# A change to a kernel

A Trainium2 kernel in Tile for eight cores. Each change is traced through the code before it is run; then its result is given, and at the end why.

## The inputs

From the reference program:

~~~python
kernel_name = 'mk_adj_ffn_d1_adj_r2_e4d03a'
~~~

The reference program's inputs, by name, type and shape, before any split over the cores:

~~~text
x: bfloat16 [16, 512, 256]
adj: bfloat16 [16, 512, 512]
L0_gnn_W1: bfloat16 [512, 256]
L0_gnn_b1: bfloat16 [512]
L0_gnn_gamma: bfloat16 [512]
L0_gnn_beta: bfloat16 [512]
L0_gnn_W2: bfloat16 [256, 512]
L0_gnn_b2: bfloat16 [256]
L0_ffn_weight: bfloat16 [256, 256]
~~~

## The kernel

This version passes the check below.

~~~python
import concourse.bass as bass
from concourse import mybir
from concourse.libnrt import PhysicalAddress, get_dma_mask_from_physical, logical_to_physical_core_id
BF = mybir.dt.bfloat16
F32 = mybir.dt.float32
ALU = mybir.AluOpType
ACT = mybir.ActivationFunctionType
AX = mybir.AxisListType
ET = mybir.EngineType
PSUM = bass.MemoryType.PSUM
GROUPS = [list(range(8))]
EPS = 1e-5
FMAX = 448.0
SPLIT = 2.0 ** 20
GRID = 1.5 * 2.0 ** 14
FLT_MIN = 1.1754944e-38
def input_shard_spec():
    ax = ("core_a", "core_b", "hbm")
    return {"x": (ax, None, None), "adj": (ax, None, None)}
def kernel(tc, ins, outs):
    nc = tc.nc
    out = outs[0]
    x, adj = ins["x"], ins["adj"]
    V, A, G, T = nc.vector, nc.scalar, nc.gpsimd, nc.tensor
    with (
        tc.tile_pool(name="const", bufs=1) as cp,
        tc.tile_pool(name="work", bufs=1) as wp,
        tc.tile_pool(name="ps", bufs=6, space=PSUM) as ps,
        tc.tile_pool(name="ps2", bufs=2, space=PSUM) as ps2,
    ):
        def ct(shape, dt, name):
            return cp.tile(shape, dt, name=name)
        def two(shape, dt, name):
            return [wp.tile(shape, dt, name=f"{name}{b}") for b in range(2)]
        def big(shape, dt, name):
            return ps.tile(shape, dt, tag="big", name=name)
        def misc(shape, dt, name):
            return ps2.tile(shape, dt, tag="misc", name=name)
        aT = two([128, 4, 512], BF, "aT")
        x_sb = two([128, 4, 256], BF, "x")
        wf_sb = ct([128, 2, 256], BF, "wf")
        rows = ct([12, 128], BF, "rows")
        b2_bc = ct([128, 256], BF, "b2bc")
        identf = ct([128, 128], F32, "identf")
        ident = ct([128, 128], BF, "ident")
        ones = ct([128, 128], BF, "ones")
        onesf = ct([1, 128], F32, "onesf")
        meanw = ct([128, 128], BF, "meanw")
        epst = ct([128, 1], F32, "epst")
        W1T = ct([128, 2, 512], BF, "W1T")
        W2T = ct([128, 4, 256], BF, "W2T")
        W2g = ct([128, 4, 257], BF, "W2g")
        gw = ct([128, 4, 256], BF, "gw")
        colb = ct([128, 4], BF, "colb")
        cols = ct([128, 12], F32, "cols")
        bW2 = ct([128, 256], F32, "bW2")
        wq = ct([128, 512], BF, "wq")
        osw = ct([128, 1], F32, "osw")
        HT = [[wp.tile([128, 512], BF, name=f"HT{b}{k}") for k in range(4)] for b in range(2)]
        HB = [[wp.tile([128, 512], BF, name=f"HB{b}{k}") for k in range(4)] for b in range(2)]
        S = [[wp.tile([128, 512], BF, name=f"S{b}{k}") for k in range(4)] for b in range(2)]
        uT = [[wp.tile([128, 512], BF, name=f"uT{b}{k}") for k in range(2)] for b in range(2)]
        hT = [[wp.tile([128, 512], BF, name=f"hT{b}{k}") for k in range(4)] for b in range(2)]
        hq = [[wp.tile([128, 512], BF, name=f"hq{b}{k}") for k in range(4)] for b in range(2)]
        xw = [[wp.tile([128, 512], BF, name=f"xw{b}{k}") for k in range(2)] for b in range(2)]
        x1 = [[wp.tile([128, 256], F32, name=f"x1{b}{k}") for k in range(4)] for b in range(2)]
        x2 = [[wp.tile([128, 512], F32, name=f"x2{b}{k}") for k in range(2)] for b in range(2)]
        xn = two([128, 4, 256], BF, "xn")
        xr = two([128, 4, 256], F32, "xr")
        xb = two([128, 4, 256], F32, "xb")
        cnt = two([128, 4], F32, "cnt")
        be = [two([128, 2], F32, f"be{b}") for b in range(2)]
        dr = two([128, 4], F32, "dr")
        Dn = two([128, 4], F32, "Dn")
        Dnb = two([128, 512], F32, "Dnb")
        st1 = two([128, 4, 6], F32, "st1")
        mv1 = two([128, 4, 2], F32, "mv1")
        sd1 = two([128, 4], F32, "sd1")
        rs1 = two([128, 4], F32, "rs1")
        hs = two([128, 4], F32, "hs")
        hv = two([128, 4], F32, "hv")
        sdh = two([128, 4], F32, "sdh")
        rsh = two([128, 4], F32, "rsh")
        Dh = two([128, 4], BF, "Dh")
        s2 = two([128, 4], F32, "s2")
        vs2 = two([128, 4], F32, "vs2")
        sd2 = two([128, 4], F32, "sd2")
        r2 = two([128, 4], F32, "r2")
        nb2 = two([128, 4], F32, "nb2")
        rmax = two([128, 4], F32, "rmax")
        lmx = wp.tile([128, 9], F32, name="lmx")
        eng = {ET.PE, ET.DVE, ET.Activation, ET.Pool, ET.SP}
        def ht_v(b, k):
            V.tensor_scalar(HT[b][k][:], aT[b][:, k, :], 0.0, 0.0, op0=ALU.not_equal, op1=ALU.add, accum_out=cnt[b][:, k:k + 1])
        def be1_v(b, h):
            V.tensor_scalar(be[b][h][:], cnt[b][:, 2 * h:2 * h + 2], 1.0, None, op0=ALU.max)
        def be2_v(b, h):
            V.reciprocal(be[b][h][:], be[b][h][:])
        def hb_g(b, k):
            G.tensor_scalar(HB[b][k][:], HT[b][k][:], be[b][k // 2][:, k % 2:k % 2 + 1], None, op0=ALU.mult)
        def hb_a(b, k):
            A.mul(HB[b][k][:], HT[b][k][:], be[b][k // 2][:, k % 2:k % 2 + 1])
        def hb_v(b, k):
            V.tensor_scalar(HB[b][k][:], HT[b][k][:], be[b][k // 2][:, k % 2:k % 2 + 1], None, op0=ALU.mult)
        pds = [None, None]
        def pd_mm(b):
            pds[b] = misc([128, 4], F32, f"pd{b}")
            for t in range(4):
                for k in range(4):
                    T.matmul(pds[b][:, t:t + 1], HT[b][k][:, t * 128:(t + 1) * 128], aT[b][:, k, 0:1],
                             start=(k == 0), stop=(k == 3))
        def dn1_v(b):
            V.tensor_scalar(dr[b][:], pds[b][:], FLT_MIN, None, op0=ALU.max)
        def dn2_v(b):
            V.reciprocal(dr[b][:], dr[b][:])
        def dn3_v(b):
            V.scalar_tensor_tensor(Dn[b][:], pds[b][:], 0.0, dr[b][:], op0=ALU.is_gt, op1=ALU.mult)
        def dn4_v(b):
            V.tensor_copy(Dh[b][:], Dn[b][:])
        def pb_mm(b):
            pb = big([128, 512], F32, f"pb{b}")
            for t in range(4):
                T.matmul(pb[:, t * 128:(t + 1) * 128], Dh[b][:, t:t + 1].to_broadcast([128, 128]), ident[:], start=True, stop=True)
            A.copy(Dnb[b][:], pb[:])
        pss = [None, None]
        def s_alloc(b):
            pss[b] = [big([128, 512], F32, f"pS{b}{i}") for i in range(4)]
        def s_mm(b, k, last):
            for i in range(4):
                T.matmul(pss[b][i][:, i * 128:], HB[b][k][:, i * 128:(i + 1) * 128], HT[b][k][:, i * 128:], start=(k == 0), stop=last)
        def s_ev(b):
            for i in range(4):
                A.copy(S[b][i][:, i * 128:], pss[b][i][:, i * 128:])
        def s_tr(b):
            p = big([128, 768], BF, f"pST{b}")
            for i in range(3):
                for j in range(i + 1, 4):
                    o = (0, 0, 128, 384)[j] + i * 128
                    T.transpose(p[:, o:o + 128], S[b][i][:, j * 128:(j + 1) * 128], ident[:])
            for j in range(1, 4):
                o = (0, 0, 128, 384)[j]
                A.copy(S[b][j][:, 0:j * 128], p[:, o:o + j * 128])
        def bn_v(b, t):
            V.bn_stats(st1[b][:, t, :], x_sb[b][:, t, :])
        def bna_v(b):
            for t in range(4):
                V.bn_aggr(mv1[b][:, t, :], st1[b][:, t, :])
        def ln1_sd(b):
            A.activation(sd1[b][:], mv1[b][:, :, 1], ACT.Sqrt, bias=epst[:])
        def rs1_v(b):
            V.reciprocal(rs1[b][:], sd1[b][:])
        def xn_v(b, t):
            V.tensor_scalar(xn[b][:, t, :], x_sb[b][:, t, :], mv1[b][:, t, 0:1], rs1[b][:, t:t + 1],
                            op0=ALU.subtract, op1=ALU.mult)
        def residual(b):
            G.tensor_tensor(xr[b][:], xb[b][:], xn[b][:], op=ALU.add)
        def xplus(b):
            G.tensor_tensor(xb[b][:], x_sb[b][:], b2_bc[:].unsqueeze(1).to_broadcast([128, 4, 256]), op=ALU.add)
        pcs = []
        def rows_mm():
            pcs.append(misc([128, 12], BF, "pc"))
            T.transpose(pcs[0][:], rows[:], ident[0:12, 0:12])
        def gw_a():
            for k in range(4):
                A.mul(gw[:, k, :], W2T[:, k, :], cols[:, 4 + k:5 + k])
        pms = []
        def pm_mm():
            pm = big([128, 2, 256], F32, "pm")
            pms.append(pm)
            for k in range(4):
                T.matmul(pm[:, 0, :], meanw[:], gw[:, k, :], start=(k == 0), stop=(k == 3))
            for k in range(4):
                T.matmul(pm[:, 1, :], colb[:, k:k + 1].to_broadcast([128, 128]), W2T[:, k, :], start=(k == 0), stop=(k == 3))
            A.copy(bW2[:], pm[:, 1, :])
        def w2g_v():
            V.tensor_tensor(W2g[:, :, 0:256], gw[:], pms[0][:, 0, :].unsqueeze(1).to_broadcast([128, 4, 256]), op=ALU.subtract)
        wm = ct([128, 1], F32, "wm")
        wm1 = ct([1, 1], F32, "wm1")
        ws = ct([128, 1], F32, "ws")
        ws17 = ct([128, 1], F32, "ws17")
        wqc = ct([128, 512], BF, "wqc")
        wqd = ct([128, 512], BF, "wqd")
        wv = ct([128, 512], F32, "wv")
        wm2 = ct([128, 2], F32, "wm2")
        def wffn_a(k):
            V.tensor_reduce(wm2[:, k:k + 1], wf_sb[:, k, :], axis=AX.X, op=ALU.max, apply_absolute_value=True)
        def wffn_b():
            pwf = misc([1, 128], F32, "wfr")
            T.transpose(pwf[:], wm[:], identf[:])
            V.tensor_reduce(wm1[:], pwf[:], axis=AX.X, op=ALU.max)
        def wffn_c():
            pb = misc([128, 1], F32, "wfb")
            T.matmul(pb[:], onesf[:], wm1[:], start=True, stop=True)
            V.tensor_scalar(osw[:], pb[:], 1e-12, 1.0 / FMAX, op0=ALU.max, op1=ALU.mult)
            V.reciprocal(ws[:], osw[:])
        wflat = wf_sb[:].rearrange("p k o -> p (k o)")
        def wffn_d():
            V.tensor_scalar(ws17[:], ws[:], 17.0, None, op0=ALU.mult)
            V.tensor_scalar(osw[:], osw[:], 1.0 / FMAX, None, op0=ALU.mult)
        def wffn_e():
            A.activation(wqc[:], wflat, ACT.Copy, scale=ws17[:])
            A.activation(wv[:], wflat, ACT.Copy, scale=ws[:])
            G.tensor_tensor(wqd[:], wv[:], wqc[:], op=ALU.subtract)
            G.tensor_tensor(wqd[:], wqd[:], wqc[:], op=ALU.add)
        def wffn_f():
            G.tensor_scalar(wq[:], wqd[:], GRID, GRID, op0=ALU.add, op1=ALU.subtract)
        pus = [[None, None], [None, None]]
        def u_mm(b, dt):
            p = big([128, 512], F32, f"pu{b}{dt}")
            pus[b][dt] = p
            for i in range(4):
                T.matmul(p[:], xn[b][:, i, dt * 128:(dt + 1) * 128], S[b][i][:], start=(i == 0), stop=(i == 3))
        def u_v(b, dt):
            V.tensor_tensor(uT[b][dt][:], pus[b][dt][:], Dnb[b][:], op=ALU.mult)
        def conv_h(b, k):
            p = big([128, 512], F32, f"ph{b}{k}")
            for dt in range(2):
                T.matmul(p[:], W1T[:, dt, k * 128:(k + 1) * 128], uT[b][dt][:], start=(dt == 0), stop=(dt == 1))
            A.activation(hT[b][k][:], p[:], ACT.Relu, bias=cols[:, k:k + 1])
        def h_sq(b, k, e):
            e.tensor_tensor(hq[b][k][:], hT[b][k][:], hT[b][k][:], op=ALU.mult)
        pxs = [None, None]
        def x_mm(b, t2):
            if b == 0:
                pxs[0] = pxs[0] or []
                for t in (2 * t2, 2 * t2 + 1):
                    p = big([128, 257], F32, f"px0{t}")
                    pxs[0].append(p)
                    for k in range(4):
                        T.matmul(p[:], hT[0][k][:, t * 128:(t + 1) * 128], W2g[:, k, :], start=(k == 0), stop=(k == 3))
                return
            p = big([128, 2, 256], F32, f"px{b}{t2}")
            pxs[b] = (pxs[b] or []) + [p]
            for j in range(2):
                t = 2 * t2 + j
                for k in range(4):
                    T.matmul(p[:, j, :], hT[b][k][:, t * 128:(t + 1) * 128], W2g[:, k, 0:256], start=(k == 0), stop=(k == 3))
        def x_ps(b, t):
            return pxs[0][t][:, 0:256] if b == 0 else pxs[1][t // 2][:, t % 2, :]
        psts = [None, None]
        def pst_mm(b):
            psts[b] = misc([128, 4, 2], F32, f"pst{b}")
            for t in range(4):
                for c, src in enumerate((hT, hq)):
                    if b == 0 and c == 0:
                        continue
                    for k in range(4):
                        T.matmul(psts[b][:, t, c:c + 1], src[b][k][:, t * 128:(t + 1) * 128], meanw[:, 0:1],
                                 start=(k == 0), stop=(k == 3))
        def hs_v(b):
            if b == 0:
                for t in range(4):
                    V.tensor_copy(hs[0][:, t:t + 1], pxs[0][t][:, 256:257])
            else:
                V.tensor_copy(hs[b][:], psts[b][:, :, 0])
            V.scalar_tensor_tensor(hv[b][:], hs[b][:], -1.0, hs[b][:], op0=ALU.mult, op1=ALU.mult)
            V.scalar_tensor_tensor(hv[b][:], psts[b][:, :, 1], EPS, hv[b][:], op0=ALU.add, op1=ALU.add)
            V.tensor_scalar(hv[b][:], hv[b][:], EPS, None, op0=ALU.max)
        def sdh_a(b):
            A.activation(sdh[b][:], hv[b][:], ACT.Sqrt)
        def rsh_v(b):
            V.reciprocal(rsh[b][:], sdh[b][:])
        def xw_v(b, t):
            V.scalar_tensor_tensor(xw[b][t // 2][:, (t % 2) * 256:(t % 2 + 1) * 256], x_ps(b, t),
                                   rsh[b][:, t:t + 1], bW2[:], op0=ALU.mult, op1=ALU.add)
        xt = [wp.tile([128, 256], F32, name=f"xt{t}") for t in range(4)]
        def xw_ag(b, t):
            A.mul(xt[t][:], x_ps(b, t), rsh[b][:, t:t + 1])
            G.tensor_tensor(xw[b][t // 2][:, (t % 2) * 256:(t % 2 + 1) * 256], xt[t][:], bW2[:], op=ALU.add)
        pys = [None, None]
        def y_mm(b, head):
            pys[b] = [big([128, 2, 256], F32, f"py{b}{t2}") for t2 in range(2)]
            def one(t, i, start, stop):
                T.matmul(pys[b][t // 2][:, t % 2, :], S[b][i][:, t * 128:(t + 1) * 128],
                         xw[b][i // 2][:, (i % 2) * 256:(i % 2 + 1) * 256], start=start, stop=stop)
            for i in range(head):
                for t in range(4):
                    one(t, i, i == 0 and t % 2 == 0, False)
            for t in range(4):
                for i in range(head, 4):
                    one(t, i, i == 0, i == 3 and (head == 0 or t % 2 == 1))
        jks = two([128, 4, 256], F32, "jk")
        def x1_v(b, t):
            V.scalar_tensor_tensor(x1[b][t][:], pys[b][t // 2][:, t % 2, :], Dn[b][:, t:t + 1], xr[b][:, t, :], op0=ALU.mult,
                                   op1=ALU.add, accum_out=s2[b][:, t:t + 1])
        def sq_a(b, t):
            A.activation(jks[b][:, t, :], x1[b][t][:], ACT.Square, bias=s2[b][:, t:t + 1], scale=-256.0,
                         accum_out=vs2[b][:, t:t + 1])
        def rmax_v(b, t, n=1):
            V.tensor_reduce(rmax[b][:, t:t + n], jks[b][:, t:t + n, :], axis=AX.X, op=ALU.max)
        def var_v(b, e=V):
            e.tensor_scalar(vs2[b][:], vs2[b][:], 2.0 ** -24, EPS, op0=ALU.mult, op1=ALU.add)
        def lmx_v(b):
            V.scalar_tensor_tensor(lmx[:, 4 * b:4 * b + 4], rmax[b][:], 2.0 ** -16, r2[b][:], op0=ALU.mult, op1=ALU.mult)
        def r2_v(b):
            V.reciprocal(r2[b][:], vs2[b][:])
        def rs4_v(b):
            V.reciprocal(rs4[b][:], sd2[b][:])
        def sd2_a(b):
            A.activation(sd2[b][:], vs2[b][:], ACT.Sqrt, scale=1.0 / (FMAX * SPLIT) ** 2)
        def nb_v(b):
            V.scalar_tensor_tensor(nb2[b][:], s2[b][:], -1.0 / 256, rs4[b][:], op0=ALU.mult, op1=ALU.mult)
        def x2_a(b, t):
            A.activation(x2[b][t // 2][:, (t % 2) * 256:(t % 2 + 1) * 256], x1[b][t][:], ACT.Identity,
                         bias=nb2[b][:, t:t + 1], scale=rs4[b][:, t:t + 1])
        rs4 = two([128, 4], F32, "rs4")
        mx = wp.tile([16, 1], F32, name="mx")
        mine = wp.tile([16, 1], F32, name="mine")
        junk = ct([128, 1], F32, "junk")
        warm = ct([128, 512], BF, "warm")
        with tc.manual_schedule(engines=eng):
            xv = [x[b].rearrange("(t p) d -> p t d", t=4) for b in range(2)]
            nc.sync.dma_start_transpose(out=aT[0][:, 0:2, :], in_=adj[0][:, 0:256])
            nc.sync.dma_start_transpose(out=aT[0][:, 2:4, :], in_=adj[0][:, 256:512])
            nc.sync.dma_start_transpose(out=aT[1][:, 0:2, :], in_=adj[1][:, 0:256])
            nc.sync.dma_start_transpose(out=aT[1][:, 2:4, :], in_=adj[1][:, 256:512])
            nc.sync.dma_start(out=x_sb[0][:], in_=xv[0])
            nc.sync.dma_start_transpose(out=W1T[:], in_=ins["L0_gnn_W1"][:, :])
            nc.sync.dma_start_transpose(out=W2T[:], in_=ins["L0_gnn_W2"][:, :])
            nc.sync.dma_start(out=x_sb[1][:], in_=xv[1])
            nc.sync.dma_start(out=b2_bc[:], in_=ins["L0_gnn_b2"][:].unsqueeze(0).to_broadcast([128, 256]))
            nc.sync.dma_start(out=wf_sb[:], in_=ins["L0_ffn_weight"].rearrange("(k p) d -> p k d", p=128))
            G.memset(ident[:], 0.0)
            G.affine_select(out=ident[:], in_=ident[:], compare_op=ALU.not_equal, fill=1.0, base=0,
                            pattern=[[-1, 128]], channel_multiplier=1)
            V.memset(epst[:], EPS)
            V.memset(warm[:], 0.0)
            V.memset(ones[:], 1.0)
            V.memset(meanw[:], 1.0 / 512.0)
            V.memset(onesf[:], 1.0)
            V.memset(W2g[:, :, 256:257], 1.0 / 512.0)
            V.memset(lmx[:, 8:9], 1e-24)
            A.activation(junk[:], epst[:], ACT.Sqrt)
            for j, n in enumerate(["L0_gnn_b1", "L0_gnn_gamma", "L0_gnn_beta"]):
                nc.scalar.dma_start(out=rows[4 * j:4 * j + 4, :], in_=ins[n][:].rearrange("(k p) -> k p", p=128))
            V.tensor_copy(identf[:], ident[:])
            pwarm = big([128, 512], F32, "pwarm")
            for _ in range(8):
                T.matmul(pwarm[:], warm[:, 0:128], warm[:], start=True, stop=True)
            ht_v(0, 0)
            ht_v(0, 1)
            be1_v(0, 0)
            be2_v(0, 0)
            hb_a(0, 1)
            hb_v(0, 0)
            ht_v(0, 2)
            ht_v(0, 3)
            be1_v(0, 1)
            be2_v(0, 1)
            hb_a(0, 3)
            hb_v(0, 2)
            s_alloc(0)
            for k in range(4):
                s_mm(0, k, k == 3)
            s_ev(0)
            pd_mm(0)
            rows_mm()
            ht_v(1, 0)
            ht_v(1, 1)
            ht_v(1, 2)
            be1_v(1, 0)
            ht_v(1, 3)
            be2_v(1, 0)
            hb_a(1, 1)
            be1_v(1, 1)
            hb_v(1, 0)
            be2_v(1, 1)
            hb_a(1, 3)
            dn1_v(0)
            hb_v(1, 2)
            dn2_v(0)
            bn_v(0, 0)
            dn3_v(0)
            bn_v(0, 1)
            dn4_v(0)
            bn_v(0, 2)
            bn_v(0, 3)
            bna_v(0)
            s_alloc(1)
            s_mm(1, 0, False)
            s_tr(0)
            s_mm(1, 2, False)
            s_mm(1, 1, False)
            ln1_sd(0)
            pb_mm(0)
            s_mm(1, 3, True)
            s_ev(1)
            V.tensor_copy(cols[:], pcs[0][:])
            gw_a()
            xplus(0)
            rs1_v(0)
            for t in range(4):
                xn_v(0, t)
            residual(0)
            xplus(1)
            V.tensor_copy(colb[:], cols[:, 8:12])
            bn_v(1, 0)
            u_mm(0, 0)
            pd_mm(1)
            s_tr(1)
            wffn_a(0)
            u_v(0, 0)
            u_mm(0, 1)
            bn_v(1, 1)
            wffn_a(1)
            u_v(0, 1)
            V.tensor_tensor(wm[:], wm2[:, 0:1], wm2[:, 1:2], op=ALU.max)
            bn_v(1, 2)
            bn_v(1, 3)
            bna_v(1)
            ln1_sd(1)
            dn1_v(1)
            pm_mm()
            dn2_v(1)
            conv_h(0, 0)
            wffn_b()
            for k in range(1, 4):
                conv_h(0, k)
            dn3_v(1)
            rs1_v(1)
            dn4_v(1)
            pb_mm(1)
            for t in range(4):
                xn_v(1, t)
            w2g_v()
            h_sq(0, 0, G)
            h_sq(0, 1, V)
            h_sq(0, 2, G)
            h_sq(0, 3, V)
            wffn_c()
            wffn_d()
            residual(1)
            wffn_e()
            u_mm(1, 0)
            u_v(1, 0)
            u_mm(1, 1)
            u_v(1, 1)
            x_mm(0, 0)
            pst_mm(0)
            x_mm(0, 1)
            hs_v(0)
            sdh_a(0)
            rsh_v(0)
            for t in range(4):
                xw_v(0, t)
            conv_h(1, 0)
            conv_h(1, 1)
            conv_h(1, 2)
            conv_h(1, 3)
            h_sq(1, 0, G)
            h_sq(1, 1, V)
            h_sq(1, 2, G)
            h_sq(1, 3, V)
            wffn_f()
            y_mm(0, 0)
            pst_mm(1)
            x_mm(1, 0)
            x_mm(1, 1)
            for t in range(4):
                x1_v(0, t)
            sq_a(0, 0)
            sq_a(0, 1)
            sq_a(0, 2)
            hs_v(1)
            sdh_a(1)
            sq_a(0, 3)
            rsh_v(1)
            xw_v(1, 0)
            xw_v(1, 1)
            xw_ag(1, 2)
            xw_ag(1, 3)
            rmax_v(0, 0, 4)
            var_v(0)
            sd2_a(0)
            r2_v(0)
            rs4_v(0)
            lmx_v(0)
            nb_v(0)
            y_mm(1, 2)
            for t in range(4):
                x1_v(1, t)
                sq_a(1, t)
            rmax_v(1, 0)
            rmax_v(1, 1)
            rmax_v(1, 2)
            var_v(1)
            rmax_v(1, 3)
            r2_v(1)
            x2_a(0, 0)
            sd2_a(1)
            lmx_v(1)
            x2_a(0, 1)
            pr = misc([16, 128], F32, "lar")
            T.transpose(pr[0:9, :], lmx[:], identf[:])
            rs4_v(1)
            V.tensor_reduce(mx[0:9, :], pr[0:9, :], axis=AX.X, op=ALU.max)
            A.activation(mine[0:9, :], mx[0:9, :], ACT.Sqrt)
            nb_v(1)
            x2_a(0, 2)
            x2_a(0, 3)
            for t in range(4):
                V.tensor_scalar(x2[1][t // 2][:, (t % 2) * 256:(t % 2 + 1) * 256], x1[1][t][:], rs4[1][:, t:t + 1],
                                nb2[1][:, t:t + 1], op0=ALU.mult, op1=ALU.add)
            xT = [None] * 4
            xt0 = wp.tile([128, 512], F32, name="xt0")
            def x_tr(h):
                xT[h] = big([128, 512], F32, f"xT{h}")
                for j in range(4):
                    T.transpose(xT[h][:, j * 128:(j + 1) * 128], x2[h // 2][h % 2][:, j * 128:(j + 1) * 128], identf[:])
            x_tr(0)
            A.copy(xt0[:], xT[0][:])
            xT[0] = xt0
        every = wp.tile([1, 72], F32, name="every")
        with tc.collective(replica_groups=GROUPS, shared_outs=[every[:]], sems=1) as cc:
            (recv,) = cc.sems
            inc = cc.remote_dma_broadcast_einops(every[:], mine[0:9, :], remote_sem=recv, repeat="R p f -> S f (R p)")
            cc.wait_inc(recv, inc, acquire=[every[:]])
        CH = [(t, 1) for t in range(8)]
        NC = len(CH)
        res = [wp.tile([128, n * 256], BF, name=f"res{c}") for c, (_, n) in enumerate(CH)]
        land = [wp.tile([128, 7, n * 256], BF, name=f"land{c}") for c, (_, n) in enumerate(CH)]
        outv = out.rearrange("(r b) (t p) d -> b t p r d", b=2, t=4)
        def oview(c, r0, r1):
            return outv[c // 4, c % 4][:, r0:r1, :]
        am = wp.tile([128, 1], F32, name="am")
        sc = wp.tile([128, 1], F32, name="sc")
        osc = wp.tile([128, 1], F32, name="osc")
        with tc.collective(replica_groups=GROUPS, shared_outs=[l[:] for l in land], sems=NC) as cc:
            with tc.manual_schedule(engines={ET.PE, ET.DVE, ET.Activation}):
                pa = misc([128, 72], F32, "pa")
                T.matmul(pa[:], onesf[:], every[:], start=True, stop=True)
                x_tr(1)
                x_tr(2)
                V.tensor_reduce(am[:], pa[:], axis=AX.X, op=ALU.max)
                V.reciprocal(sc[:], am[:])
                scd = wp.tile([128, 1], F32, name="scd")
                tb = [wp.tile([128, 512], F32, name=f"tb{h}") for h in range(4)]
                xv2 = [wp.tile([128, 512], F32, name=f"xv{h}") for h in range(4)]
                xa = [wp.tile([128, 256], F32, name=f"xa{c}") for c in range(NC)]
                qT = [wp.tile([128, 256], BF, name=f"qT{c}") for c in range(NC)]
                pf = [None] * NC
                def half(tiles, c):
                    return tiles[c // 2][:, (c % 2) * 256:(c % 2 + 1) * 256]
                def mag(c, n=1):
                    A.activation(tb[c // 2][:, (c % 2) * 256:(c % 2 + n) * 256], xT[c // 2][:, (c % 2) * 256:(c % 2 + n) * 256],
                                 ACT.Abs, scale=sc[:])
                def val(c, n=1):
                    A.activation(xv2[c // 2][:, (c % 2) * 256:(c % 2 + n) * 256], xT[c // 2][:, (c % 2) * 256:(c % 2 + n) * 256],
                                 ACT.Copy, scale=scd[:])
                def up(c, d0=0, d1=256):
                    V.scalar_tensor_tensor(xa[c][:, d0:d1], half(tb, c)[:, d0:d1], GRID, half(xv2, c)[:, d0:d1], op0=ALU.max, op1=ALU.add)
                def down(c, d0=0, d1=256):
                    V.scalar_tensor_tensor(qT[c][:, d0:d1], half(tb, c)[:, d0:d1], GRID, xa[c][:, d0:d1], op0=ALU.max, op1=ALU.subtract)
                def mm(c):
                    pf[c] = big([128, 256], F32, f"pf{c}")
                    for dt in range(2):
                        T.matmul(pf[c][:], qT[c][:, dt * 128:(dt + 1) * 128], wq[:, dt * 256:(dt + 1) * 256], start=(dt == 0), stop=(dt == 1))
                def fin(c):
                    V.scalar_tensor_tensor(res[c][:], pf[c][:], osc[:], x1[c // 4][c % 4][:], op0=ALU.mult, op1=ALU.add)
                for d in (0, 128):
                    A.activation(tb[0][:, d:d + 128], xT[0][:, d:d + 128], ACT.Abs, scale=sc[:])
                V.tensor_scalar(xv2[0][:, 0:256], xT[0][:, 0:256], sc[:], 1.0 / SPLIT, op0=ALU.mult, op1=ALU.mult)
                V.tensor_scalar(scd[:], sc[:], 1.0 / SPLIT, None, op0=ALU.mult)
                mag(1)
                val(1)
                up(0, 0, 128)
                up(0, 128, 256)
                down(0, 0, 128)
                down(0, 128, 256)
                V.scalar_tensor_tensor(osc[:], am[:], -1.0, osw[:], op0=ALU.mult, op1=ALU.mult)
                mm(0)
                x_tr(3)
                for h in range(1, 4):
                    mag(2 * h, 2)
                    val(2 * h, 2)
                for c in range(1, NC):
                    up(c)
                    fin(c - 1)
                    down(c)
                    mm(c)
                fin(NC - 1)
            for arm in tc.SwitchCoreId([ET.Pool, ET.SP], n=128):
                me = arm.logical % 8
                base = arm.logical - me
                dst = logical_to_physical_core_id(base, arm.node_id_4)
                if me == 0:
                    total = sum(bin(get_dma_mask_from_physical(
                        logical_to_physical_core_id(base + r, arm.node_id_4), dst)).count("1") for r in range(1, 8))
                    cc.wait_entry_barrier(synchronizes=[l[:] for l in land])
                    def own(c):
                        nc.sync.dma_start(out=oview(c, 0, 1)[:, 0, :], in_=res[c][:])
                    own(0)
                    own(1)
                    for c in range(NC):
                        cc.wait_inc(cc.sems[c], total, acquire=[land[c][:]])
                        nc.sync.dma_start(out=oview(c, 1, 8), in_=land[c][:])
                        if 1 < c + 1 < NC:
                            own(c + 1)
                else:
                    for c in range(NC):
                        pa = PhysicalAddress.from_phys(dst, node_id=arm.node_id_4)
                        cc.remote_dma(land[c][:, me - 1, :], res[c][:], remote_sem=cc.sems[c], pid=pa.pnc,
                                      routing_id=pa.rid,
                                      dma_engine_mask=get_dma_mask_from_physical(arm.pa.phys, dst))
~~~

## The check

Each version is built for the chip and then run in the instruction-level simulator with its race detector on. The run must end, and the outputs must be finite and agree with the reference within bounds. A version can fail by a data race, a semaphore race, a deadlock, NaN or inf, wrong values, a read of memory that it has not written, or a refusal by the build. The simulator fills memory that was never written with NaN and refuses most reads of bytes that still belong to an earlier tile. Tile gives a tile its slot at its first write; tiles of one tag take their slots in the order in which the code first writes them, while other ready work may be reordered; a deadlock over slots is found when the kernel is built. The race detector takes semaphore waits and drains, with what follows from them, as order. Queue order serves between TensorE's matmuls and transposes, except in the row-tile case below; on another engine it does not order a compute instruction's write after an earlier compute instruction's read, whatever the distance. It also counts as data races, when nothing orders them, two engines on one PSUM bank and 32-partition quadrant, reads included; two matmuls from different row tiles of one tiling mode into one bank and quadrant; and two Pool instructions in which different Q7 cores both read or both write the same 16 partitions, the cores being counted from each operand's start partition. A wait on an engine's compute instruction covers its earlier compute instructions. Most reads of SBUF or PSUM bytes last written under another tensor's name are refused, padding included.

## Change 1, to the kernel above

~~~diff
--- before.py
+++ after.py
@@ -25,8 +25,8 @@
     with (
         tc.tile_pool(name="const", bufs=1) as cp,
         tc.tile_pool(name="work", bufs=1) as wp,
-        tc.tile_pool(name="ps", bufs=6, space=PSUM) as ps,
-        tc.tile_pool(name="ps2", bufs=2, space=PSUM) as ps2,
+        tc.tile_pool(name="ps", bufs=7, space=PSUM) as ps,
+        tc.tile_pool(name="ps2", bufs=1, space=PSUM) as ps2,
     ):
         def ct(shape, dt, name):
             return cp.tile(shape, dt, name=name)
@@ -221,22 +221,15 @@
             e.tensor_tensor(hq[b][k][:], hT[b][k][:], hT[b][k][:], op=ALU.mult)
         pxs = [None, None]
         def x_mm(b, t2):
-            if b == 0:
-                pxs[0] = pxs[0] or []
-                for t in (2 * t2, 2 * t2 + 1):
-                    p = big([128, 257], F32, f"px0{t}")
-                    pxs[0].append(p)
-                    for k in range(4):
-                        T.matmul(p[:], hT[0][k][:, t * 128:(t + 1) * 128], W2g[:, k, :], start=(k == 0), stop=(k == 3))
-                return
-            p = big([128, 2, 256], F32, f"px{b}{t2}")
-            pxs[b] = (pxs[b] or []) + [p]
-            for j in range(2):
-                t = 2 * t2 + j
+            w = 257 if b == 0 else 256
+            pxs[b] = pxs[b] or []
+            for t in (2 * t2, 2 * t2 + 1):
+                p = big([128, w], F32, f"px{b}{t}")
+                pxs[b].append(p)
                 for k in range(4):
-                    T.matmul(p[:, j, :], hT[b][k][:, t * 128:(t + 1) * 128], W2g[:, k, 0:256], start=(k == 0), stop=(k == 3))
+                    T.matmul(p[:], hT[b][k][:, t * 128:(t + 1) * 128], W2g[:, k, 0:w], start=(k == 0), stop=(k == 3))
         def x_ps(b, t):
-            return pxs[0][t][:, 0:256] if b == 0 else pxs[1][t // 2][:, t % 2, :]
+            return pxs[b][t][:, 0:256]
         psts = [None, None]
         def pst_mm(b):
             psts[b] = misc([128, 4, 2], F32, f"pst{b}")
@@ -263,10 +256,6 @@
         def xw_v(b, t):
             V.scalar_tensor_tensor(xw[b][t // 2][:, (t % 2) * 256:(t % 2 + 1) * 256], x_ps(b, t),
                                    rsh[b][:, t:t + 1], bW2[:], op0=ALU.mult, op1=ALU.add)
-        xt = [wp.tile([128, 256], F32, name=f"xt{t}") for t in range(4)]
-        def xw_ag(b, t):
-            A.mul(xt[t][:], x_ps(b, t), rsh[b][:, t:t + 1])
-            G.tensor_tensor(xw[b][t // 2][:, (t % 2) * 256:(t % 2 + 1) * 256], xt[t][:], bW2[:], op=ALU.add)
         pys = [None, None]
         def y_mm(b, head):
             pys[b] = [big([128, 2, 256], F32, f"py{b}{t2}") for t2 in range(2)]
@@ -412,13 +401,13 @@
             dn1_v(1)
             pm_mm()
             dn2_v(1)
+            dn3_v(1)
+            dn4_v(1)
             conv_h(0, 0)
             wffn_b()
             for k in range(1, 4):
                 conv_h(0, k)
-            dn3_v(1)
             rs1_v(1)
-            dn4_v(1)
             pb_mm(1)
             for t in range(4):
                 xn_v(1, t)
@@ -464,24 +453,26 @@
             hs_v(1)
             sdh_a(1)
             sq_a(0, 3)
+            rmax_v(0, 0)
             rsh_v(1)
             xw_v(1, 0)
             xw_v(1, 1)
-            xw_ag(1, 2)
-            xw_ag(1, 3)
-            rmax_v(0, 0, 4)
-            var_v(0)
+            xw_v(1, 2)
+            var_v(0, G)
             sd2_a(0)
+            xw_v(1, 3)
+            rmax_v(0, 1, 2)
+            y_mm(1, 2)
             r2_v(0)
-            rs4_v(0)
-            lmx_v(0)
-            nb_v(0)
-            y_mm(1, 2)
             for t in range(4):
                 x1_v(1, t)
                 sq_a(1, t)
+            rmax_v(0, 3)
             rmax_v(1, 0)
+            lmx_v(0)
             rmax_v(1, 1)
+            rs4_v(0)
+            nb_v(0)
             rmax_v(1, 2)
             var_v(1)
             rmax_v(1, 3)
~~~

### Trace

1. The hunks, in order.
 - Pools: tag "big" goes from 6 to 7 PSUM slots and tag "misc" from 2 to 1, so 8 banks in total as before.
 - `x_mm` and `x_ps`: batch 1 changes from two tiles `[128, 2, 256]` to four tiles `[128, 256]` under "big". Batch 0 keeps four tiles of 257 columns.
 - `xt` and `xw_ag` are deleted (SBUF shrinks).
 - `dn3_v(1)` and `dn4_v(1)` move ahead of `conv_h(0, 0)` and `wffn_b()`.
 - Tail: `rmax_v(0, 0, 4)` splits into (0,0), (0,1,2) and (0,3). `xw_ag(1, 2)` and `xw_ag(1, 3)` become `xw_v`, and `var_v(0)` goes to Pool. `y_mm(1, 2)` stands before `r2_v(0)`, and `lmx_v(0)`, `rs4_v(0)`, `nb_v(0)` come later.

2. Sizes. The widest "big" tiles are 512 fp32 = 2048 bytes, one bank; `[128, 768]` bf16 is 1536 bytes and `[128, 257]` fp32 is 1028 bytes. "misc" tiles are at most `[16, 128]` or `[1, 128]` fp32 = 512 bytes. 7 + 1 = 8 banks, the number that the Trainium skill's PSUM page gives per partition. It fits exactly.

3. "misc" with one slot. The first writes come in this order: pd0, pc, pd1, wfr, wfb, pst0, pst1, lar, pa. Each must wait for the last reader of its predecessor, so each pair is tested for a cycle.

4. pd0 to pc. TensorE runs `pd_mm(0)` and then `rows_mm()` at once, so the transpose into pc waits for `dn3_v(0)`, which is later in the code. Does VectorE need anything from TensorE behind that transpose? Its queue up to `dn3_v(0)` holds `ht_v(1, 0..3)`, `be1_v`, `be2_v`, `hb_v(1, 0)`, `dn1_v(0)`, `hb_v(1, 2)`, `dn2_v(0)`, `bn_v(0, 0)`. They read `aT[1]`, `HT[1]`, `cnt`, `be`, `dr[0]`, pd0 and `x_sb[0]`, all from DMA, VectorE or the finished `pd_mm(0)`. `HB[1]` and `HT[1]` are tiles of their own. TensorE stalls here, but VectorE comes through and the slot is freed. Slots go by first write and the other engines' ready work may run, so a reader later in the text is no cycle as long as nothing ahead of it on its own queue needs the waiting transpose or TensorE work behind it.

5. pc to pd1. The reader is `V.tensor_copy(cols[:], pcs[0][:])`. Ahead of it on VectorE stand `dn4_v(0)`, `bn_v` and `bna_v(0)`, none of which needs TensorE. `pd_mm(1)` is behind `u_mm(0, 0)`, which needs `xn_v(0, t)`, themselves behind the copy. Already ordered.

6. pd1 to wfr. pd1 is read by `dn1_v(1)` and `dn3_v(1)`. In the old order `wffn_b`'s reduce stood ahead of `dn3_v(1)` on VectorE; with one slot the reduce would wait for the transpose, the transpose for `dn3_v(1)`, and that for the reduce. After the move the VectorE order is `dn1_v(1)`, `dn2_v(1)`, `dn3_v(1)`, `dn4_v(1)`, reduce. Do the four need later TensorE work? The last PSUM reader ahead of them is `u_v(0, 1)`, fed by `u_mm(0, 1)`, which precedes the wfr transpose. The cycle is broken. `dn3_v` still follows `dn2_v` through `dr[1]`.

7. wfr to wfb: the matmul reads `wm1`, which the only reader of wfr writes. wfb to pst0: the sole reader is `V.tensor_scalar(osw[:], pb[:], ...)`, and ahead of it on VectorE are `xn_v(1, t)`, `w2g_v` and two `h_sq`. These need `pm_mm` and `conv_h(0, 0..3)`, all before `wffn_c`'s matmul on TensorE. `h_sq(0, 3, V)` needs `conv_h(0, 3)`, also earlier. No cycle.

8. pst0 to pst1: `hs_v(0)` needs `pst_mm(0)` and all px0 tiles, the last from `x_mm(0, 1)`. On TensorE that precedes `pst_mm(1)`. pst1 to lar: `hs_v(1)` reads pst1, and lar's transpose is behind `y_mm(1, 2)`, which already needs xw[1] and so `hs_v(1)`. lar to pa: the reduce into `mx` comes before the first collective. All close.

9. "big" with seven slots, before the change in x_mm. Early: pwarm + pS0 (4) = 5, then pS1 (4) waits for some of `s_ev(0)`, whose inputs are complete. Then pS1 (4) + pST0 + pb0 = 6. px0 takes 4, with pu1 released by `u_v(1, ...)` before. ph1 tiles are freed one by one by the Relu on ScalarE. Nothing is tighter than before.

10. The growth. py0 (2) + px1 (4) = 6, and `y_mm(1, 2)` asks for two more, 8 against 7. So one py0 tile must go first. Its readers are `x1_v(0, 0)` to `x1_v(0, 3)`, which stand ahead of `hs_v(1)` on VectorE and need only `y_mm(0, 0)`, `Dn[0]` and `xr[0]`. Neither lies behind `y_mm(1, 2)`. `y_mm(1, 2)` itself needs `xw[1]`, which comes after those `x1_v` in the same queue. Both py0 banks are free in time; px1 banks free as `xw_v(1, t)` reads them. Later xT0, xT1, xT2, pf0, xT3 and pf1 to pf7 arrive with at most a handful live.

11. Values of `x_mm` for b = 1: w = 256, t runs 0,1 then 2,3, and the list index equals t, as `x_ps` uses it. Each group begins with `start` in a bank of its own. All 256 columns that `xw_v` reads are written. For b = 0 the slice `0:257` equals the old whole row, and `pxs[0][t][:, 256:257]` in `hs_v(0)` survives.

12. `xw_v(1, 2)` and `xw_v(1, 3)` on VectorE: one PSUM input, a `[128, 1]` SBUF scalar, and `bW2` in SBUF. The Trainium skill's PSUM page allows one PSUM tensor input, so this is legal. The arithmetic equals A.mul followed by the Pool add. No other use of `xt` or `xw_ag` is left; `xt0` is a separate tile.

13. `var_v(0, G)`: `vs2[0]` is SBUF fp32, so Pool may touch it. All operands start at partition 0, so each core stays on its own 16 partitions. The writers are `sq_a(0, 0..3)` through `accum_out`, all earlier in the code; readers `sd2_a(0)` and `r2_v(0)` are later. Tile derives the cross-engine waits. Does Pool wait on something behind it? Its queue ahead holds `h_sq(1, 0)`, `h_sq(1, 2)` and `wffn_f`, which need only conv and `wqd`.

14. Order on the tail. ScalarE: `sdh_a(1)` (needs `hs_v(1)`), `sq_a(0, 3)`, `sd2_a(0)` (needs Pool), `sq_a(1, t)`. VectorE: `rmax_v(0, 0)` needs `sq_a(0, 0)`, which comes before `sdh_a(1)`. `rsh_v(1)` and `xw_v` follow, then `rmax_v(0, 1, 2)`, `r2_v(0)`, and `x1_v(1, t)`. Each waits only for something earlier; no cycle.

15. Coverage: `rmax[0]` columns 0, 1 to 2 and 3 are all written before `lmx_v(0)`, as is `r2[0]`. `rs4_v(0)` comes after `sd2_a(0)`, `nb_v(0)` after `rs4_v(0)`, both before `x2_a(0, 0)`. lmx is complete before the transpose into lar.

16. Forecast: no fault found. The riskiest place is the single "misc" slot, at wfr; it is closed by `dn3_v(1)` now standing before `wffn_b()`. The next is `rows_mm()`, closed by VectorE reaching `dn3_v(0)` with no TensorE work in between. The version should pass.

Verdict before the run: it passes the check (chance of passing: 88 in 100).

### Result

The version passed the check.

## Why change 1 passed

A near version deadlocked:

~~~text
concourse.bass_interp.DeadlockException: Deadlock detected!
Tile wfr_491 (needed by I-492, InstMatmult from kernel.py::189) is waiting for a slot of tag 'misc' of pool 'ps2' (bufs=1); all of that tag's slots are held by pd1_430.
If the tiles on a line above must be live at the same time, raise bufs= for their tag or give some of them another tag.
Core 0, ins I-493, InstTensorReduce from kernel.py::190 deadlocked waiting for instruction I-492, InstMatmult from kernel.py::189 to complete in instruction I-493
Core 0, ins I-495, InstMatmult from kernel.py::218 deadlocked waiting for instruction I-492, InstMatmult from kernel.py::189 to start in instruction I-495
[cut]
~~~

From that version to this one:

~~~diff
--- before.py
+++ after.py
@@ -402,11 +402,11 @@
             pm_mm()
             dn2_v(1)
+            dn3_v(1)
+            dn4_v(1)
             conv_h(0, 0)
             wffn_b()
             for k in range(1, 4):
                 conv_h(0, k)
-            dn3_v(1)
             rs1_v(1)
-            dn4_v(1)
             pb_mm(1)
             for t in range(4):
~~~

The risky place is tag "misc", now one slot. Tiles of one tag are first written in code order, so wfr takes the slot after pd1, and pd1 must first lose its last reader, `dn3_v(1)`.

The near version left `dn3_v(1)` behind `wffn_b()`. VectorE then met wffn_b's `V.tensor_reduce(wm1[:], pwf[:], ...)` first. That reduce needs the transpose into wfr, the transpose needs pd1's slot, and pd1 is held until `dn3_v(1)`, queued behind the reduce. The message names the first two links: wfr_491, needed by I-492, waits for a slot held by pd1_430, and I-493, the InstTensorReduce, waits for I-492. I-495, by its line number the matmul of `conv_h`, waits for I-492 to start. That `dn3_v(1)` is queued behind the reduce is read from the code.

Here `dn3_v(1)` and `dn4_v(1)` stand right after `dn2_v(1)`, so the release needs nothing behind wfr. The rule comes from the message and from the first-write order of a tag. The old kernel had the late order too; `bufs=2` protected it, since wfr could take the slot that pd1 did not hold.

Tag "big" holds as well: py0, px1 and py1 ask for 2 + 4 + 2 = 8 of 7 slots, but the `x1_v(0, t)` and `xw_v(1, t)` reads that release earlier tiles need nothing from `y_mm(1, 2)`.

The trace in hindsight. Step 6 decided it: it derived the reduce, transpose and `dn3_v(1)` cycle, two links of which the near run printed, and showed the move breaks it.

Step 10 is false in "So one py0 tile must go first": 8 tiles against 7 slots need one of the six earlier tiles released, and a px1 tile serves as well. `xw_v(1, 0)`, the only reader of the first px1 tile, writes what the first matmul of `y_mm(1, 2)` reads, so it comes before `y_mm(1, 2)` can start. Its conclusion stands.

The pass settles the slot questions of steps 4 to 10 and the Pool and VectorE moves of steps 12 to 14 for the checker; no chip run is shown.

To carry over. When a PSUM tag is cut to one slot, list its tiles in first-write order and check that each tile's last reader does not sit, on its own engine's queue, behind an instruction that needs the next tile.
